# Graph layer: neighbour maximum, linear attention mixer and top-two expert routing

A Trainium2 kernel in Tile, and a series of changes to it. Each change is traced through the code, then its result is given.

The edges, ordered by destination, lie as 128 lanes by 782 columns: four slices of 240, 161, 228 and 126 columns and a tail of 27. GpSimd gathers neighbour rows into windows of pool `win`, VectorE folds running maxima over them, and TensorE transposes serve the scan that carries a maximum from lane to lane. `token_tile` then normalises and routes each tile; `Stream` runs the experts on dispatched rows of groups 0 to 2, `combine` gathers the results back, and tile 0 goes through all eight experts in `dense_tile`. These parts are generators whose yields on a tick clock fix the order in which the code is traced; Tile supplies semaphores and slots, and `move` chains each plain transfer behind the one before. `bad` counts broken assumptions, and a nonzero count sends the kernel into a general path.

## The inputs

The reference program's inputs, by name, type and shape:

~~~text
x: float32 [3125, 256]
src: int32 [100000]
dst: int32 [100000]
L0_gnn_theta_w: float32 [256, 256]
L0_gnn_theta_b: float32 [256]
L0_gnn_phi_w: float32 [256, 256]
L0_gnn_phi_b: float32 [256]
L0_mix_w_qkv: float32 [1536, 256]
L0_mix_w_out: float32 [256, 512]
L0_mix_b_out: float32 [256]
L0_ffn_Wr: float32 [256, 8]
L0_ffn_br: float32 [8]
L0_ffn_ln_g: float32 [8, 256]
L0_ffn_ln_b: float32 [8, 256]
L0_ffn_W1: float32 [8, 256, 1024]
L0_ffn_b1: float32 [8, 1024]
L0_ffn_W2: float32 [8, 1024, 256]
L0_ffn_b2: float32 [8, 256]
~~~

## The kernel

This version passes the check below. Parts that the changes do not touch are left out, as marked.

~~~python
from contextlib import ExitStack
import concourse.bass as bass
import concourse.tile as tile
from concourse import mybir
from concourse._compat import with_exitstack
from concourse.masks import make_identity
F32 = mybir.dt.float32
BF16 = mybir.dt.bfloat16
I32 = mybir.dt.int32
I16 = mybir.dt.int16
U32 = mybir.dt.uint32
AF = mybir.ActivationFunctionType
OP = mybir.AluOpType
AX = mybir.AxisListType
PSUM = bass.MemoryType.PSUM
DRAM = bass.MemoryType.DRAM
P = 128
N = 3125
NT = 25
NP = NT * P
TAIL = N - (NT - 1) * P
D = 256
NE = 100000
T = 782
EP = P * T
HEADS, DH = 8, 64
INNER = HEADS * DH
E = 8
H = 1024
FC = H // P
DENSE = (5, 6, 7, 0, 1, 2, 3, 4)
SM = 4 + FC
EPS = 1e-5
NEG = -1.0e38
GROUPS = ((12, 25), (6, 12), (1, 6), (0, 1))
STEPS = (240, 161, 228, 126)
CAPS = (512, 256, 256)
G = len(GROUPS)
COL = [sum(STEPS[:g]) for g in range(G + 1)]
FIRST = 4
REST = T - COL[G]
W = 8
WN = 5
KEPT = 6
LAG, STORED, PER_MIX = 6, 4, 6
PER_TILE = (5, 7, 4)
TICK = 1.25
ROWS = 256
KEYS = 391
KR = EP // KEYS
DUMP = NP
MAGIC = 1597463007.0
@with_exitstack
def gps_layer(ctx: ExitStack, tc: tile.TileContext, x, src, dst, thetaT, phiT, gbias, wq, wkvT,
              woT, bout, wr, br, small, w12, b2, out):
    nc = tc.nc
    keep = ctx.enter_context(tc.tile_pool(name="keep", bufs=1))
    dram = ctx.enter_context(tc.tile_pool(name="dram", bufs=1, space=DRAM))
    clock = {"now": 0.0, "edges": 0, "tasks": 0, "pe": 0.0}
    def on_pe(us):
        clock["pe"] = max(clock["pe"], clock["now"]) + us / TICK
    def row_index(ap):
        return bass.IndirectOffsetOnAxis(ap=ap, axis=0)
    issued = []
    ahead = []
    def behind(now):
        for a in now:
            for b in ahead:
                tc.add_manual_dep(a.ins, b.ins.name, mybir.DependencyInfo(
# ... lines 70 to 73 left out
    def move(queue, to, of):
        now = queue.dma_start(to, of)
        if moved:
            tc.add_manual_dep(now.ins, moved[-1].ins.name, mybir.DependencyInfo(
                mybir.DependencyClass.NoSync, mybir.DependencyReason.DATA), reason="issue order")
        moved[:] = [now]
    def gather(to, table, index):
        got = nc.gpsimd.indirect_dma_start(out=to, out_offset=None, in_=table, in_offset=row_index(index))
        behind([got])
# ... lines 83 to 89 left out
    b_d = dram.tile([NP, D], F32, name="b_d")
    s_d = dram.tile([EP + 1, D], F32, name="s_d")
    xs_d = [dram.tile([E * cap + 2 * P * (GROUPS[g][1] - GROUPS[g][0]), D], F32, name=f"xs_d{g}")
            for g, cap in enumerate(CAPS)]
    ys_d = [dram.tile([E * cap + 1, D], F32, name=f"ys_d{g}") for g, cap in enumerate(CAPS)]
    ident = keep.tile([P, P], F32, name="ident")
    make_identity(nc, ident)
    win = ExitStack()
    wide = win.enter_context(tc.tile_pool(name="win", bufs=WN))
    mm = win.enter_context(tc.tile_pool(name="mm", bufs=2, space=PSUM))
    early = ExitStack()
    ea = early.enter_context(tc.tile_pool(name="early", bufs=1))
    apart = keep.tile([P, P], F32, name="apart")
    nc.gpsimd.iota(apart, pattern=[[1, P]], base=0, channel_multiplier=-1, allow_small_or_imprecise_dtypes=True)
    before = keep.tile([P, P], F32, name="before")
    nc.vector.tensor_scalar(before, apart, 0.0, None, op0=OP.is_gt)
    def to_next(pool, apart):
        one_more = pool.tile([P, P], F32, name="one_more")
        nc.vector.tensor_scalar(one_more, apart, -1.0, None, op0=OP.is_equal)
        wraps = pool.tile([P, P], F32, name="wraps")
# ... lines 110 to 112 left out
    one_less = ea.tile([P, P], F32, name="one_less")
    nc.vector.tensor_scalar(one_less, apart, 1.0, None, op0=OP.is_equal)
    wraps_b = ea.tile([P, P], F32, name="wraps_b")
    nc.vector.tensor_scalar(wraps_b, apart, float(1 - P), None, op0=OP.is_equal)
    ones = keep.tile([P, P], F32, name="ones")
    nc.vector.memset(ones, 1.0)
    count = keep.tile([P, E], F32, name="count")
    nc.gpsimd.iota(count, pattern=[[1, E]], base=0, channel_multiplier=0, allow_small_or_imprecise_dtypes=True)
    one_h = keep.tile([P, 1], BF16, name="one_h")
    nc.vector.memset(one_h, 1.0)
    node = keep.tile([P, NT], F32, name="node")
    nc.gpsimd.iota(node, pattern=[[P, NT]], base=0, channel_multiplier=1, allow_small_or_imprecise_dtypes=True)
    lane = node[:, 0:1]
    eps = keep.tile([P, 1], F32, name="eps")
    nc.vector.memset(eps, EPS)
    real = keep.tile([P, 1], F32, name="real")
    nc.vector.tensor_scalar(real, lane, float(TAIL), None, op0=OP.is_lt)
    dstI = ea.tile([P, T], I32, name="dstI")
    srcI = keep.tile([P, T], I32, name="srcI")
    cut = keep.tile([P, T], F32, name="cut")
    x_sb = keep.tile([P, NT, D], F32, name="x_sb")
    SPLIT = GROUPS[0][0]
    xn_lo = keep.tile([P, SPLIT, D], F32, name="xn_lo")
    xn_hi = keep.tile([P, NT - SPLIT, D], F32, name="xn_hi")
    def xn2(i):
        return xn_lo[:, i, :] if i < SPLIT else xn_hi[:, i - SPLIT, :]
# ... lines 139 to 141 left out
    end_i = keep.tile([P, NT], I32, name="end_i")
    to_node = keep.tile([P, G, NT], F32, name="to_node")
    through = keep.tile([P, G, P], BF16, name="through")
    am_w = keep.tile([P, 2, 2 * D], F32, name="am_w")
    bias = keep.tile([1, 2 * D], F32, name="bias")
    wr_sb = keep.tile([P, 2, E], F32, name="wr_sb")
    br_sb = keep.tile([1, E], F32, name="br_sb")
    b2_sb = keep.tile([E, D], F32, name="b2_sb")
    sm = keep.tile([P, SM, E], F32, name="sm")
    table = keep.tile([P, 1], F32, name="table")
    no_edge = keep.tile([P, FIRST, NT], F32, name="no_edge")
    bad = keep.tile([P, 2 * G - 1], F32, name="bad")
    share = keep.tile([P, 2, NT], F32, name="share")
    slot_i = keep.tile([P, 2, NT], I32, name="slot_i")
    from_i = keep.tile([P, 2, NT], I32, name="from_i")
    full = keep.tile([P, E], F32, name="full")
    nc.vector.memset(bad, 0.0)
    def rows_of(of, g):
        n = STEPS[g] if g < G else REST
        return of[P * COL[g]:P * (COL[g] + n)].rearrange("(p t) -> p t", t=n)
    x_rows = x[0:(NT - 1) * P].rearrange("(i p) d -> p i d", p=P)
    def load_x():
        nc.vector.memset(x_sb[:, NT - 1, :], 0.0)
        for i0 in range(0, NT - 1, 6):
            move(nc.sync, x_sb[:, i0:i0 + 6, :], x_rows[:, i0:i0 + 6, :])
        move(nc.sync, x_sb[0:TAIL, NT - 1, :], x[(NT - 1) * P:N])
    def moments(pool, of, n):
        st = pool.tile([P, nc.vector.BN_STATS_DIM], F32, name=f"st{n}")
        nc.vector.bn_stats(st, of)
        mv = pool.tile([P, nc.vector.BN_AGGR_DIM], F32, name=f"mv{n}")
        nc.vector.bn_aggr(mv, st)
        return mv[:, 0:1], mv[:, 1:2]
    def normalize(to, of, mean, rs):
        nc.vector.tensor_scalar(to, of, mean, rs, op0=OP.subtract, op1=OP.mult)
    def norm_stages(work, ps, i, wb=None, b_rows=None, held=None):
        mean, var = moments(work, x_sb[:, i, :], 0)
        rs = work.tile([P, 1], F32, name="rs")
# ... lines 179 to 181 left out
        xn = work.tile([P, D], F32, name="xn")
        normalize(xn, x_sb[:, i, :], mean, rs)
        tr = ps.tile([P, 2, P], F32, name="tr")
# ... lines 185 to 189 left out
        if wb is not None:
            bp = ps.tile([P, D], F32, name="bp")
# ... lines 192 to 194 left out
            if i % 5 == 0:
                held["bt"] = work.tile([P, 5, D], F32, name="bt", bufs=2)
# ... lines 197 to 205 left out
    def search(pool, work, ps, flat):
        table = flat.rearrange("(r t) -> r t", t=KEYS)
        ends = work.tile([P, 2], I32, name="ends")
        with nc.allow_non_contiguous_dma(reason="one edge of each run"):
            for k in range(2):
                move(nc.sync, ends[:, k:k + 1], table[k * P:(k + 1) * P, KEYS - 1:KEYS])
        ends_f = work.tile([P, 2], F32, name="ends_f")
        nc.vector.tensor_copy(ends_f, ends)
        row = work.tile([P, NP], I16, name="row")
        nc.gpsimd.iota(row, pattern=[[1, NP]], base=0, channel_multiplier=0)
        past_p = ps.tile([P, NT, 2], F32, name="past_p")
        for k in range(2):
            past = work.tile([P, NP], BF16, name="past")
            nc.vector.tensor_scalar(past, row, ends_f[:, k:k + 1], None, op0=OP.is_le)
            for i in range(NT):
                nc.tensor.matmul(past_p[:, i, k:k + 1], past[:, i * P:(i + 1) * P], one_h, start=True, stop=True)
        run = pool.tile([P, NT], F32, name="run")
        nc.vector.tensor_reduce(run, past_p, AX.X, OP.add)
        keys = {}
        def fetch():
            run_i = pool.tile([P, NT], I32, name="run_i")
            nc.vector.tensor_copy(run_i, run)
            for i in reversed(range(NT)):
                keys[i] = pool.tile([P, KEYS], I32, name=f"keys{i}")
                gather(keys[i], table, run_i[:, i:i + 1])
        return run, keys, fetch
    def places(pool, ps, run, keys, bound, following):
        upto = pool.tile([P, NT + 1], F32, name="upto")
        nc.vector.memset(upto[:, NT:NT + 1], 0.0)
        for i in reversed(range(NT)):
            hit = pool.tile([P, KEYS], BF16, name="hit", bufs=2)
# ... lines 237 to 240 left out
        next_p = ps.tile([P, NT], F32, name="mm")
# ... lines 242 to 244 left out
        has = pool.tile([P, NT], F32, name="has")
# ... lines 246 to 250 left out
    def borders(pool, ps, firsts, lasts, ok, following):
        n = len(firsts)
        fl = pool.tile([P, 2, n + 1], F32, name="fl")
# ... lines 254 to 258 left out
        next_p = ps.tile([P, n], F32, name="mm")
# ... lines 260 to 262 left out
        to = pool.tile([P, n], F32, name="to")
        nc.vector.tensor_tensor(to, fl[:, 1, 0:n], next_p, OP.not_equal)
        nc.vector.tensor_scalar(to, to, ok, None, op0=OP.mult)
        valid = pool.tile([P, n], F32, name="valid")
        nc.vector.tensor_scalar(valid, fl[:, 1, 0:n], 0.0, None, op0=OP.is_ge)
        nc.vector.tensor_tensor(to, to, valid, OP.mult)
        dump = pool.tile([P, 1], F32, name="dump")
# ... lines 270 to 275 left out
        new = pool.tile([P, P], F32, name="new")
        rows = pool.tile([P, 2, P], F32, name="rows")
        for g in range(n):
            rows_p = ps.tile([P, 2, P], F32, name="mm")
# ... lines 280 to 286 left out
            rows = pool.tile([P, 2, P], F32, name="rows")
# ... lines 288 to 291 left out
            nc.vector.tensor_scalar(through[:, g, :], through[:, g, :], NEG, None, op0=OP.mult)
    def cuts(dstI, lo, hi):
        nc.vector.tensor_tensor(cut[:, lo + 1:hi], dstI[:, lo + 1:hi], dstI[:, lo:hi - 1], OP.not_equal)
        nc.vector.tensor_scalar(cut[:, lo + 1:hi], cut[:, lo + 1:hi], NEG, None, op0=OP.mult)
    def fold(g, j, t, last):
        if last is not None:
            nc.vector.scalar_tensor_tensor(g[:, j, :], last, cut[:, t:t + 1], g[:, j, :], op0=OP.add, op1=OP.max)
        return g[:, j, :]
    def carry(pool, ps, g, last, chain, carried):
        lt_p = ps.tile([P, 2, P], F32, name="mm")
        for c in range(2):
            nc.tensor.transpose(lt_p[:, c, :], last[:, c * P:(c + 1) * P], ident)
        on_pe(0.7)
        yield 3
        st = pool.tile([P, 2, P], F32, name="ct", bufs=2)
        for c in range(2):
            nc.vector.tensor_tensor_scan(st[:, c, :], through[:, g, :], lt_p[:, c, :],
                                         chain[0][:, c, P - 1:P] if chain else 0.0, op0=OP.add, op1=OP.max)
        chain[:] = [st]
        yield 2
        cr_p = ps.tile([P, D], F32, name="mm")
        for c in range(2):
            nc.tensor.transpose(cr_p[:, c * P:(c + 1) * P], st[:, c, :], ident)
        on_pe(0.7)
        yield 3
        cr = pool.tile([P, D + 1], F32, name=f"cr{g}", bufs=1)
        nc.vector.memset(cr[:, D:D + 1], 1.0)
        nc.vector.tensor_copy(cr[:, 0:D], cr_p)
        carried[g] = cr
    def last_rows(work, i, table):
        r1 = work.tile([P, D], F32, name="r1", bufs=4)
        gather(r1, table, end_i[:, i:i + 1])
        return r1
    def without_edges(ps, i):
        am = ps.tile([P, 2 * D], F32, name="mm")
# ... lines 327 to 334 left out
    def roots(work, v):
        y = work.tile([P, 2], F32, name="root")
        nc.vector.tensor_scalar(y.bitcast(I32), v.bitcast(I32), -0.5, MAGIC, op0=OP.mult, op1=OP.add)
        nc.vector.tensor_scalar(v, v, -0.5, None, op0=OP.mult)
        for _ in range(3):
            t = work.tile([P, 2], F32, name="root_t")
            nc.vector.tensor_mul(t, y, y)
            nc.vector.tensor_mul(t, t, v)
            nc.vector.scalar_tensor_tensor(y, t, 1.5, y, op0=OP.add, op1=OP.mult)
        return y
    def token_tile(work, ps, i, r1, slices, carried, top, top_i, newton=False, then=None,
                   also=None, at_once=False):
        xi = x_sb[:, i, :]
        def after(ticks):
            return min(ticks, 2) if at_once else ticks
        picks = []
        for g in slices:
            picks.append(work.tile([P, P], F32, name="oh", bufs=G))
            nc.vector.tensor_scalar(picks[-1], apart, to_node[:, g, i:i + 1], None, op0=OP.is_equal)
        yield after(3)
        if also is not None:
            while "rows" not in also:
                yield 0.5
            nc.vector.tensor_max(r1, r1, also["rows"])
            nc.vector.tensor_max(r1[0:FIRST, :], r1[0:FIRST, :], also["first"])
        r2 = ps.tile([P, D + 1], F32, name="am")
        for k, g in enumerate(slices):
            while g not in carried:
                yield 1
            nc.tensor.matmul(r2, picks[k], carried[g], start=(k == 0), stop=(k == len(slices) - 1))
        on_pe(0.65 * len(slices))
        yield after(3)
        none = work.tile([P, 1], F32, name="none")
# ... lines 368 to 374 left out
        rs = work.tile([P, 2], F32, name="rs1")
# ... lines 376 to 385 left out
        off = work.tile([P, 1], F32, name="off")
        nc.vector.scalar_tensor_tensor(off, mean, -1.0, rs[:, 0:1], op0=OP.mult, op1=OP.mult)
        xt = work.tile([P, D], F32, name="xt")
        nc.scalar.activation(xt, xi, AF.Identity, bias=off, scale=rs[:, 0:1])
        if then:
            both = work.tile([P, 1], F32, name="both")
            nc.vector.tensor_mul(both, rs[:, 0:1], rs[:, 1:2])
            normalize(xn2(i), xi, mean, both)
            then()
        else:
            nc.scalar.activation(xn2(i), xt, AF.Copy, scale=rs[:, 1:2])
        yield after(3)
        tr = ps.tile([P, 2, P], F32, name="mm")
# ... lines 399 to 402 left out
        xtT = work.tile([P, 2, P], F32, name="xtT", bufs=1)
        nc.scalar.copy(xtT, tr)
        yield after(2)
        lg = ps.tile([P, E], F32, name="mm")
# ... lines 407 to 410 left out
        yield after(4)
        nc.vector.max(top, lg)
        nc.vector.max_index(top_i, top, lg)
    def shares(ro, i0, i1, top, top_i, made, wait=0):
        nt = i1 - i0
        s0, s1 = share[:, 0, i0:i1], share[:, 1, i0:i1]
        nc.vector.tensor_sub(s1, top[:, :, 0], top[:, :, 1])
        if not wait:
            nc.scalar.activation(s1, s1, AF.Tanh, scale=0.5)
        which = ro.tile([P, nt, 2], F32, name="which")
        nc.vector.tensor_copy(which, top_i[:, :, 0:2])
        pick = ro.tile([P, 2, nt, E], F32, name="pick")
        for k in range(2):
            nc.vector.tensor_tensor(pick[:, k], which[:, :, k:k + 1].to_broadcast([P, nt, E]),
                                    count[:, None, :].to_broadcast([P, nt, E]), OP.is_equal)
        made.append(pick)
        if wait:
            yield wait
            nc.scalar.activation(s1, s1, AF.Tanh, scale=0.5)
        yield 3
        nc.vector.tensor_scalar(s0, s1, 0.5, 0.5, op0=OP.mult, op1=OP.add)
        nc.vector.tensor_scalar(s1, s1, -0.5, 0.5, op0=OP.mult, op1=OP.add)
    def slots(ro, ps, g, half, i0, i1, pick, taken):
        first, cap = GROUPS[g][0], CAPS[g]
        of_group = (GROUPS[g][1] - first) * P
        nt = i1 - i0
        took = ro.tile([P, nt, E], F32, name="took")
        nc.vector.tensor_add(took, pick[:, 0], pick[:, 1])
        if i1 == NT:
            nc.vector.tensor_scalar(took[:, nt - 1, :], took[:, nt - 1, :], real, None, op0=OP.mult)
        cnt_p = ps.tile([P, 2, nt, E], F32, name="mm")
        nc.tensor.matmul(cnt_p[:, 0], before, took, start=True, stop=True)
        nc.tensor.matmul(cnt_p[:, 1], ones, took, start=True, stop=True)
        goes_on = ro.tile([P, E, nt], F32, name="goes_on")
        nc.vector.memset(goes_on, 1.0)
        nc.vector.memset(goes_on[:, :, 0:1], 0.0)
        yield 3
        tot = ro.tile([P, E, nt], F32, name="tot")
        nc.vector.tensor_copy(tot, cnt_p[:, 1].rearrange("p i e -> p e i"))
        upto = ro.tile([P, E, nt], F32, name="upto_e")
        if taken:
            nc.vector.tensor_copy(upto[:, :, 0], tot[:, :, 0])
            nc.vector.tensor_add(tot[:, :, 0], tot[:, :, 0], taken[-1])
        all_in = ro.tile([P, E, nt], F32, name=f"all_in{half}")
        nc.vector.tensor_tensor_scan(all_in.rearrange("p e i -> p (e i)"), goes_on.rearrange("p e i -> p (e i)"),
                                     tot.rearrange("p e i -> p (e i)"), 0.0, op0=OP.mult, op1=OP.add)
        if taken:
            nc.vector.tensor_copy(tot[:, :, 0], upto[:, :, 0])
        taken.append(all_in[:, :, nt - 1])
        nc.vector.tensor_sub(upto, all_in, tot)
        rank = ro.tile([P, nt, E], F32, name="rank")
        nc.vector.tensor_tensor(rank, cnt_p[:, 0], upto.rearrange("p e i -> p i e"), OP.add)
        over = ro.tile([P, nt, E], F32, name="over")
        nc.vector.tensor_scalar(over, rank, float(cap), None, op0=OP.is_ge)
        lost = ro.tile([P, nt, E], F32, name="lost")
        nc.vector.tensor_tensor(lost, over, took, OP.mult)
        nc.vector.tensor_reduce(bad[:, 1 + 2 * g + half:2 + 2 * g + half], lost.rearrange("p i e -> p (i e)"), AX.X, OP.add)
        yield 1
        base = ro.tile([P, E], F32, name="base")
        nc.vector.tensor_scalar(base, count, float(cap), None, op0=OP.mult)
        nc.vector.tensor_tensor(rank, rank, base[:, None, :].to_broadcast([P, nt, E]), OP.add)
        dump = ro.tile([P, nt], F32, name="dump2")
        nc.vector.tensor_scalar(dump, node[:, i0:i1], float(E * cap - first * P), None, op0=OP.add)
        away = ro.tile([P, nt, E], F32, name="away")
        nc.vector.tensor_tensor(away, dump[:, :, None].to_broadcast([P, nt, E]), rank, OP.subtract)
        nc.vector.tensor_tensor(away, away, over, OP.mult)
        nc.vector.tensor_tensor(rank, rank, away, OP.add)
        yield 1
        mine = ro.tile([P, 2, nt, E], F32, name="mine")
        nc.vector.tensor_tensor(mine, pick, rank[:, None, :, :].to_broadcast([P, 2, nt, E]), OP.mult)
        slot_f = ro.tile([P, 2, nt], F32, name="slot_f")
        nc.vector.tensor_reduce(slot_f, mine, AX.X, OP.add)
        nc.vector.tensor_scalar(from_i[:, :, i0:i1], slot_f, float(E * cap), None, op0=OP.min)
        out2 = ro.tile([P, nt], F32, name="out2")
        nc.vector.tensor_scalar(out2, slot_f[:, 1, :], float(E * cap), float(of_group), op0=OP.is_ge, op1=OP.mult)
        nc.vector.tensor_tensor(slot_f[:, 1, :], slot_f[:, 1, :], out2, OP.add)
        nc.vector.tensor_copy(slot_i[:, :, i0:i1], slot_f)
    def rows_in(i):
        return P if i < NT - 1 else TAIL
    HALF = FC * D
    def first_of(w):
        return w.rearrange("p (c f k) -> p c f k", c=2, f=FC)
    def second_of(w):
        return w.rearrange("p (f d) -> p f d", f=FC)
    def load_w(pool, e, queue, parts=None):
        w = pool.tile([P, 2 * HALF], F32, name="w")
# ... lines 497 to 503 left out
    class Units:
        def __init__(self, ps, act, n, whole=False):
            self.ps, self.act, self.n, self.behind, self.whole = ps, act, n, None, whole
        def run(self, e, w1t, xe, w2t, done, between):
            n = self.n
            hT = []
            for f in range(FC):
                hp = self.ps.tile([P, ROWS], F32, name="hp")
                for c in range(2):
                    nc.tensor.matmul(hp[:, 0:n], w1t[:, c, f, :], xe[:, c, 0:n], start=(c == 0), stop=(c == 1))
                hT.append(self.act.tile([P, ROWS], F32, name="hT", bufs=14))
# ... lines 515 to 522 left out
        def second(self, f):
# ... lines 524 to 532 left out
            for k in range(f * per, (f + 1) * per):
                r, q = k // FC, k % FC
                if q == 0:
                    yp[r] = self.ps.tile([P, D], F32, name="yp")
                nc.tensor.matmul(yp[r], hT[q][:, r * P:(r + 1) * P], w2t[:, q, :], start=(q == 0),
                                 stop=(q == FC - 1 and self.whole))
            on_pe(per * 0.43)
        def last(self):
            for f in range(FC + 1):
                self.second(f)
                yield
    def room(least=0.25):
        return max(least, clock["pe"] - clock["now"] - 2)
    class Stream:
# ... lines 547 to 551 left out
        def add(self, g):
            self.lots += [(g, e, h) for e in range(E) for h in range(CAPS[g] // ROWS)]
        def two(self, what, v):
# ... lines 555 to 557 left out
            return rows.rearrange("(k p s) d -> p k s d", p=P, k=1 if one else 2)
        def at(self, to):
            return xn_hi[:, 4 * to:4 * to + 4, :]
        def as_two(self, rows, v):
            return rows.rearrange("p (k s) d -> p k s d", k=1 if CAPS[self.lots[2 * v][0]] == 2 * ROWS else 2)
# ... lines 563 to 566 left out
        def turn(self, u):
            if ("xs", u // 2) in self.held and ("tr", u) not in self.held:
                tr = self.held["tr", u] = self.ps.tile([P, 2, ROWS], F32, name="trf", bufs=1)
# ... lines 570 to 574 left out
        def scaled(self, u):
            if ("tr", u) in self.held and ("xe", u) not in self.held:
                e = self.lots[u][1]
                xe = self.held["xe", u] = self.act.tile([P, 2, ROWS], F32, name="xe")
                for c in range(2):
                    nc.scalar.activation(xe[:, c, :], self.held["tr", u][:, c, :], AF.Identity,
                                         bias=sm[:, 2 + c, e:e + 1], scale=sm[:, c, e:e + 1])
# ... lines 582 to 587 left out
        def go(self):
# ... lines 589 to 593 left out
            while True:
                if u == len(self.lots):
                    for _ in units.last():
                        yield room()
                    units.behind = None
                    if not self.open:
                        break
                    if G - 3 in self.through:
                        nc.scalar.activation(table, eps, AF.Sqrt)
                    while u == len(self.lots):
                        yield 1
                if ("xe", u) not in self.held:
                    self.rows(u // 2)
                    yield 8
# ... lines 608 to 613 left out
                if u % 2 == 0:
                    ys = self.at(2) if v % 2 else self.act.tile([P, 4, D], F32, name="ys", bufs=1)
                def done(r, yp, u=u, ys=ys):
                    g, e, h = self.lots[u]
                    nc.tensor.matmul(yp, ident[0:E, e:e + 1].to_broadcast([E, P]), b2_sb, start=False, stop=True)
                    nc.scalar.copy(ys[:, u % 2 * 2 + r, :], yp)
                    if u % 2 and r:
                        move(nc.scalar, self.two(ys_d, u // 2), self.as_two(ys, u // 2))
                        if u + 1 == len(self.lots) or self.lots[u + 1][0] != g:
                            self.through.add(g)
# ... lines 624 to 637 left out
            for k in range(3):
                dense_w[DENSE[k]] = self.held["w", q - 2 + k]
            dense_half(0, 1, xn_hi[:, 0:FC, :].rearrange("p i d -> p (i d)"), nc.scalar)
            clock["through"] = True
    def spread(pool, i, pick):
        by = pool.tile([P, 2, E], F32, name="by", bufs=1)
        for k in range(2):
            nc.vector.tensor_scalar(by[:, k, :], pick[:, k, 0, :], share[:, k, i:i + 1], None, op0=OP.mult)
        nc.vector.tensor_add(full, by[:, 0, :], by[:, 1, :])
    def dense_tile(act, ps, mm, i, shared, w, next_w, order=range(E), ready=None):
        tr = mm.tile([P, 2, P], F32, name="mm")
        for c in range(2):
            nc.tensor.transpose(tr[:, c, :], xn2(i)[:, c * P:(c + 1) * P], ident)
        xT = act.tile([P, 2, P], F32, name="xT", bufs=1)
        nc.vector.tensor_copy(xT, tr)
        held = {}
        yield 1
        def scaled(k):
            if k < E:
                e = order[k]
                held["xe", e] = act.tile([P, 2, ROWS], F32, name="xe")
                for c in range(2):
                    nc.vector.tensor_scalar(held["xe", e][:, c, 0:P], xT[:, c, :], sm[:, c, e:e + 1],
                                            sm[:, 2 + c, e:e + 1], op0=OP.mult, op1=OP.add)
        while ready is not None and "through" not in ready:
            yield 1
        scaled(0)
        o = act.tile([P, D], F32, name="o", bufs=1)
        def second_bias():
            bt_p = mm.tile([E, P], F32, name="mm")
            nc.tensor.transpose(bt_p, full, ident)
            bt = act.tile([E, P], F32, name="bt", bufs=1)
            nc.vector.tensor_copy(bt, bt_p)
            held["bt"] = bt
        def add_bias():
            bb = mm.tile([P, D], F32, name="mm")
            nc.tensor.matmul(bb, held["bt"], b2_sb, start=True, stop=True)
            nc.vector.tensor_add(x_sb[:, i, :], x_sb[:, i, :], bb)
        units = Units(ps, act, P, True)
        for k, e in enumerate(order):
            def done(r, yp, k=k, e=e):
                if k == 0:
                    nc.vector.tensor_scalar(o, yp, full[:, e:e + 1], None, op0=OP.mult)
                else:
                    nc.vector.scalar_tensor_tensor(o, yp, full[:, e:e + 1], o, op0=OP.mult, op1=OP.add)
            between = {1: lambda k=k: scaled(k + 1)}
            if k == 1:
                between.update({3: second_bias, 5: add_bias})
            if k > 1:
                between[1] = lambda k=k: (next_w(k - 2), scaled(k + 1))
            while k == 1 and not shared:
                yield 1
            for _ in units.run(e, w[e][0], held["xe", e], w[e][1], done, between):
                yield 1
        nc.vector.tensor_add(o, o, x_sb[:, i, :])
        for _ in units.last():
            yield 1
        n = rows_in(i)
        move(nc.sync, out[i * P:i * P + n, :], o[0:n])
# ... lines 697 to 699 left out
    ET = mybir.EngineType
# ... lines 701 to 703 left out
    work = first.enter_context(tc.tile_pool(name="first", bufs=3))
    once = first.enter_context(tc.tile_pool(name="once", bufs=1))
    ps1 = first.enter_context(tc.tile_pool(name="first_p", bufs=2, space=PSUM))
    ps0 = first.enter_context(tc.tile_pool(name="past_p", bufs=1, space=PSUM))
    wb = once.tile([P, 2, D], F32, name="wb")
    move(nc.scalar, am_w[:, :, 0:D], thetaT.rearrange("(c p) o -> p c o", p=P))
    move(nc.scalar, wb, phiT.rearrange("(c p) o -> p c o", p=P))
    run, keys, run_keys = search(ea, once, ps0, dst)
    load_x()
    nc.vector.tensor_sub(wb, wb, am_w[:, :, 0:D])
    for g in range(G + 1):
        of_slice = slice(COL[g], COL[g + 1] if g < G else T)
        move(nc.sync, srcI[:, of_slice], rows_of(src, g))
        move(nc.sync, dstI[:, of_slice], rows_of(dst, g))
# ... lines 718 to 722 left out
    ea = early.enter_context(tc.tile_pool(name="early2", bufs=1))
    wkv = ea.tile([P, 2, 2 * INNER], F32, name="wkv")
    move(nc.scalar, wkv, wkvT.rearrange("(c p) e -> p c e", p=P))
    mixp = early.enter_context(tc.tile_pool(name="mix", bufs=2))
    p1 = early.enter_context(tc.tile_pool(name="p1", bufs=1, space=PSUM))
    p2 = early.enter_context(tc.tile_pool(name="p2", bufs=2, space=PSUM))
    wq_sb = ea.tile([P, INNER // P, D], F32, name="wq_sb")
    wo_sb = ea.tile([P, INNER // P, D], F32, name="wo_sb")
    ok = ea.tile([P, 1], F32, name="ok")
    cuts(dstI, 0, STEPS[0])
    def loads():
        am_b = ea.tile([1, 3 * D], F32, name="am_b")
# ... lines 735 to 740 left out
        low = ea.tile([1, D], F32, name="low")
        nc.vector.memset(low, NEG)
        zero = ea.tile([P, 1, D], F32, name="zero")
# ... lines 744 to 759 left out
    def order():
        for g in range(1, G):
            cuts(dstI, COL[g], COL[g + 1])
            yield 1
        n = G + 1
        fl = ea.tile([P, 2, n + 1], F32, name="fl")
        for g in range(n):
            end = COL[g + 1] if g < G else T
            nc.vector.tensor_copy(fl[:, 0, g:g + 1], dstI[:, COL[g]:COL[g] + 1])
            nc.vector.tensor_copy(fl[:, 1, g + 1:g + 2], dstI[:, end - 1:end])
        nc.vector.memset(fl[:, 1, 0:1], float(N))
        yield 1
        prev_p = mm.tile([P, n], F32, name="mm")
        nc.tensor.matmul(prev_p, one_less, fl[:, 1, 1:n + 1], start=True, stop=False)
        nc.tensor.matmul(prev_p, wraps_b, fl[:, 1, 0:n], start=False, stop=True)
        rises = ea.tile([P, T - 1], BF16, name="rises")
        nc.vector.tensor_tensor(rises, dstI[:, 1:T], dstI[:, 0:T - 1], OP.is_gt)
        yield 1
        nc.vector.tensor_reduce(bad[:, 0:1], rises, AX.X, OP.add)
        yield 1
        flag = ea.tile([P, 2 * n], F32, name="flag")
        nc.vector.memset(flag[:, n:n + 1], 0.0)
        nc.vector.tensor_tensor(flag[:, 0:n], fl[:, 0, 0:n], prev_p, OP.is_gt)
        for g in range(1, n):
            nc.vector.tensor_scalar(flag[:, n + g:n + g + 1], fl[:, 0, g:g + 1],
                                    float(GROUPS[g - 1][0] * P if g < G else FIRST), None, op0=OP.is_ge)
        rise = ea.tile([P, 1], F32, name="rise")
        nc.vector.tensor_reduce(rise, flag, AX.X, OP.add)
        nc.vector.tensor_add(bad[:, 0:1], bad[:, 0:1], rise)
        yield 1
        all_p = mm.tile([P, 1], F32, name="mm")
# ... lines 791 to 801 left out
    def first_nodes():
        part = ea.tile([P, REST], I32, name="part")
        nc.vector.tensor_scalar(part, srcI[:, COL[G]:T], P - 1, None, op0=OP.bitwise_and)
        low = ea.tile([P, REST], F32, name="of_lane")
        nc.vector.tensor_scalar(low, part, lane, None, op0=OP.subtract)
        part = ea.tile([P, REST], I32, name="part")
        nc.vector.tensor_scalar(part, srcI[:, COL[G]:T], 7, None, op0=OP.logical_shift_right)
        high = ea.tile([P, REST], F32, name="of_tile")
# ... lines 810 to 814 left out
        for t0 in range(0, REST, some):
            n = min(some, REST - t0)
            ones_of = []
            for name, at, width in (("lanes", low, P), ("tiles", high, FIRST * NT)):
                ones_of.append(ea.tile([P, some, width], BF16, name=name))
# ... lines 820 to 822 left out
            count_p = mm.tile([P, FIRST * NT], F32, name="mm")
# ... lines 824 to 831 left out
    dots_p = p1.tile([P, 4, P], F32, name="dots_p")
    def mixer_weights():
        wm = ea.tile([P, 2 * 2 * HEADS], F32, name="wm")
# ... lines 835 to 838 left out
    def mixer(i):
        kv = p2.tile([P, 2, INNER], F32, name="kv")
# ... lines 841 to 845 left out
        sq = mixp.tile([P, 2 * HEADS, DH], F32, name="sq")
        nc.scalar.activation(sq, kv.rearrange("p k (h e) -> p (k h) e", e=DH), AF.Square)
        vn = mixp.tile([P, INNER], F32, name="vn")
        nc.scalar.copy(vn, kv[:, 1, :])
        yield 3
        var = mixp.tile([P, 2 * HEADS], F32, name="var")
        nc.vector.tensor_reduce(var, sq, AX.X, OP.add)
        yield 2
        rs = mixp.tile([P, 2 * HEADS], F32, name="rsk")
# ... lines 855 to 857 left out
        both = mixp.tile([P, HEADS], F32, name="both")
        nc.vector.tensor_mul(both, rs[:, 0:HEADS], rs[:, HEADS:2 * HEADS])
        kn = mixp.tile([P, HEADS, DH], F32, name="kn")
# ... lines 861 to 867 left out
    def mixer_product():
        yield 6
        dt = ea.tile([P, 4, P], F32, name="dt")
# ... lines 871 to 875 left out
        gs = ea.tile([P, 4, D], F32, name="gs")
        for r in range(4):
            gp = mm.tile([P, D], F32, name="mm")
# ... lines 879 to 881 left out
        for c in range(2):
            mp = mm.tile([P, D], F32, name="mm")
# ... lines 884 to 887 left out
    tasks = []
    def start(task, at=None):
        clock["tasks"] += 1
        tasks.append([clock["now"] if at is None else at, clock["tasks"], task])
    def tick():
        while True:
# ... lines 894 to 897 left out
            before_it = len(issued)
            wait = next(one[2], None)
            if wait is None:
                tasks.remove(one)
            else:
                one[0] += wait
            clock["now"] += len(issued) - before_it
    late = ExitStack()
    at_hand = {}
    chain = []
    def open_late():
        early.close()
        for name, n in (("tok", 2), ("route", 1), ("wts", 3), ("act", 2), ("first", 1)):
            at_hand[name] = late.enter_context(tc.tile_pool(name=name, bufs=n))
        at_hand["ffp"] = late.enter_context(tc.tile_pool(name="ffp", bufs=2, space=PSUM))
        at_hand["amp"] = late.enter_context(tc.tile_pool(name="amp", bufs=1, space=PSUM))
        at_hand["ffn"] = Stream(at_hand["wts"], at_hand["act"], at_hand["ffp"])
        start(at_hand["ffn"].go())
    class Both:
        def tile(self, shape, dt, name):
            return (at_hand["amp"] if name == "am" else mm).tile(shape, dt, name=name)
    both_ps = Both()
    carried = {}
    routed = set()
    def routed_tile(i, *args, **also):
        yield from token_tile(at_hand["tok"], both_ps, i, *args, **also)
        routed.add(i)
    def dispatch(g, half, i0, i1, top, top_i, taken):
# ... lines 926 to 928 left out
        yield 1
        made = []
        at = i0 - GROUPS[g][0]
        rest = shares(ro, i0, i1, top[:, at:at + i1 - i0, :], top_i[:, at:at + i1 - i0, :], made,
                      15 if g == G - 2 and half == 0 else 0)
        start(rest, clock["now"] + next(rest))
        yield from slots(ro, mm, g, half, i0, i1, made[0], taken)
        yield 3 if g == G - 2 else 9
        put = []
        for i in range(i0, i1):
# ... lines 939 to 942 left out
    def group(g):
        i0, i1 = GROUPS[g]
        ro = at_hand["route"]
        top = ro.tile([P, i1 - i0, E], F32, name="top")
        top_i = ro.tile([P, i1 - i0, E], U32, name="top_i")
        rows = s_d[0:1 + P * COL[g + 1], :]
        slices = range(g + 1)
        start(carry(at_hand["tok"], mm, g, clock["last"], chain, carried), clock["now"] + (2 if g == G - 1 else 0))
        yield STORED if g < G - 1 else 0
        if g == G - 1:
            shared = []
            dense = dense_tile(at_hand["act"], at_hand["ffp"], mm, 0, shared, dense_w, next_dense,
                               DENSE, clock)
            start(routed_tile(0, last_rows(at_hand["tok"], 0, rows), slices, carried, top[:, 0, :], top_i[:, 0, :],
                              newton=True, then=lambda: start(dense), also=ends, at_once=True))
            while 0 not in routed:
                yield 1
            made = []
            yield from shares(ro, 0, 1, top, top_i, made)
            spread(at_hand["act"], 0, made[0])
            shared.append(True)
# ... lines 964 to 966 left out
        half = (i0 + i1 + 1) // 2
        waiting = [dispatch(g, 0, i0, half, top, top_i, taken), dispatch(g, 1, half, i1, top, top_i, taken)]
        for one in waiting:
            start(one)
        for i in range(i0, i1):
            start(routed_tile(i, last_rows(at_hand["tok"], i, rows), slices, carried, top[:, i - i0, :],
                              top_i[:, i - i0, :], newton=g == 1, at_once=g == G - 2))
            yield PER_TILE[g]
        if g == 0:
            start(rest_without_edges())
        while any(t[2] is one for t in tasks for one in waiting):
            yield 1
        yield 5
# ... lines 980 to 988 left out
    odd = keep.tile([1, 1], I32, name="odd")
    def verdict():
        sum_p = mm.tile([1, 2 * G - 1], F32, name="mm")
        nc.tensor.matmul(sum_p, ones[:, 0:1], bad, start=True, stop=True)
        yield 4
        odd_f = keep.tile([1, 1], F32, name="odd_f")
        nc.vector.tensor_reduce(odd_f, sum_p, AX.X, OP.add)
        nc.vector.tensor_copy(odd, odd_f)
    def rest_without_edges():
        for i in (*range(6, 12), *range(1, 6), 0):
            start(without_edges(mm, i))
            yield 4
    dense_w = {}
    def dense_half(e, k, to, queue=nc.sync):
        move(queue, to, w12[e, :, k * HALF:(k + 1) * HALF])
        dense_w.setdefault(e, {})[k] = (first_of, second_of)[k](to)
# ... lines 1005 to 1009 left out
    def first_maxima():
# ... lines 1011 to 1018 left out
        for i in range(NT):
            bring(i + 1)
            b = xn_lo[:, SPLIT - 2 + i % 2, :]
            for k in range(FIRST):
                if i == 0:
                    nc.vector.tensor_scalar(of_k[:, k, :], b, no_edge[:, k, 0:1], None, op0=OP.add)
                else:
                    nc.vector.scalar_tensor_tensor(of_k[:, k, :], b, no_edge[:, k, i:i + 1], of_k[:, k, :], op0=OP.add,
                                                   op1=OP.max)
                yield 1.4
        most = at_hand["first"].tile([P, 2, FIRST], F32, name="most")
        for c in range(2):
            tr = mm.tile([P, FIRST, P], F32, name="mm")
            for k in range(FIRST):
                nc.tensor.transpose(tr[:, k, :], of_k[:, k, c * P:(c + 1) * P], ident)
            on_pe(1.2)
# ... lines 1035 to 1037 left out
        rows_p = mm.tile([FIRST, 2, P], F32, name="mm")
# ... lines 1039 to 1042 left out
        ends["first"] = at_hand["first"].tile([FIRST, D], F32, name="first")
        nc.vector.tensor_copy(ends["first"], rows_p.rearrange("k c p -> k (c p)"))
    def end_ones(j):
        return xn_lo[:, SPLIT - KEPT // 2:SPLIT, :].rearrange("p i (c k) -> p (i c) k", k=P)[:, j, :]
    def last_ends():
        g = G - 1
        tok = at_hand["tok"]
        end_f = tok.tile([P, 1], F32, name="end_f", bufs=1)
        nc.vector.tensor_copy(end_f, end_i[:, 0:1])
        run_at = tok.tile([P, 1], F32, name="run_at", bufs=1)
        nc.vector.tensor_scalar(run_at, lane, float(STEPS[g]), None, op0=OP.mult)
        yield 2
        row_p = mm.tile([P, P], F32, name="mm")
# ... lines 1056 to 1058 left out
        row = tok.tile([P, P], F32, name="end_row", bufs=1)
# ... lines 1060 to 1064 left out
        here_p = mm.tile([P, 1], F32, name="mm")
# ... lines 1066 to 1069 left out
        none = tok.tile([P, 1], F32, name="none_here", bufs=1)
# ... lines 1071 to 1073 left out
    def pick_ends(j, rows):
        if j == 0:
            ends["p"] = at_hand["amp"].tile([P, D + 1], F32, name="am")
        nc.tensor.matmul(ends["p"][:, 0:D], end_ones(j), rows, start=(j == 0), stop=(j == KEPT - 1))
        on_pe(0.5)
        if j == KEPT - 1:
            yield 1.5
            ends["rows"] = at_hand["tok"].tile([P, D], F32, name="kept", bufs=1)
            nc.scalar.activation(ends["rows"], ends["p"][:, 0:D], AF.Identity, bias=ends["none"])
        yield 1
    def combine(g, i, nt):
        y = wide.tile([P, W, D], F32, name="g")
        rows = [y[:, k * (W // 2):k * (W // 2) + nt, :] for k in range(2)]
        for t in range(nt):
            for k in range(2):
                gather(rows[k][:, t, :], ys_d[g][:], from_i[:, k, i + t:i + t + 1])
            yield 1
        yield 10
        while "shared" not in clock:
            yield 1
        for t in range(nt):
            for k, also in enumerate((x_sb[:, i + t, :], rows[0][:, t, :])):
                nc.vector.scalar_tensor_tensor(rows[k][:, t, :], rows[k][:, t, :], share[:, k, i + t:i + t + 1], also,
                                               op0=OP.mult, op1=OP.add)
            yield 1
        n = rows_in(i)
        to = out[i * P:i * P + n] if nt == 1 else out[i * P:(i + nt) * P].rearrange("(t p) d -> p t d", p=P)
        move(nc.sync, to, rows[1][0:n, 0, :] if nt == 1 else rows[1])
    def combines(g):
        i0, i1 = GROUPS[g]
        whole = i1 - (i1 == NT)
        for i in range(i0, whole, W // 2):
            nt = min(W // 2, whole - i)
            start(combine(g, i, nt))
            yield 2 * nt
            if g == 0 and i == i0 + W // 2:
                while "shared" not in clock:
                    yield 1
                yield 6
                for k in range(2):
                    dense_half(1, k, wide.tile([P, HALF], F32, name="g"))
        if i1 == NT:
            start(combine(g, NT - 1, 1))
            yield 2
    def finale():
        for g in range(G - 1):
            while g not in at_hand["ffn"].through:
                yield 1
            yield from combines(g)
# ... lines 1123 to 1164 left out
    for g in range(G):
        for w, (t0, n) in enumerate(starts(g)):
            wins[g, w] = wide.tile([P, W, D], F32, name="g")
# ... lines 1168 to 1183 left out
    with tc.If(wrong > 0), tc.tile_pool(name="general", bufs=1) as ge:
        flat_d = dram.tile([EP], I32, name="flat_d")
        dstI = ge.tile([P, T], I32, name="dstI")
        with tc.tile_pool(name="sort", bufs=1) as so, tc.tile_pool(name="sort_w", bufs=2) as sw, \
                tc.tile_pool(name="sort_p", bufs=1, space=PSUM) as ps:
            LOW = 64
            rec = so.tile([P, T, 2], I32, name="rec")
            raw = so.tile([P, T], I32, name="raw")
            nc.sync.dma_start(raw, dst.rearrange("(p t) -> p t", p=P))
            nc.vector.tensor_scalar(rec[:, :, 0], raw, -1.0, float(N - 1), op0=OP.mult, op1=OP.add)
            raw = so.tile([P, T], I32, name="raw")
            nc.sync.dma_start(raw, src.rearrange("(p t) -> p t", p=P))
            nc.vector.tensor_copy(rec[:, :, 1], raw)
            digit = so.tile([P, T], I32, name="digit")
            key = so.tile([P, T], F32, name="key")
            all1 = so.tile([P, T], F32, name="all1")
            nc.vector.memset(all1, 1.0)
            pos = so.tile([P, T], F32, name="pos")
            posI = so.tile([P, T], I32, name="posI")
            num = so.tile([P, LOW], F32, name="num")
            for step in range(2):
# ... lines 1205 to 1211 left out
                for v in range(kinds):
                    eq = sw.tile([P, T], F32, name="eq")
                    nc.vector.tensor_scalar(eq, key, float(v), None, op0=OP.is_equal)
                    nc.vector.tensor_reduce(num[:, v:v + 1], eq, AX.X, OP.add)
                pre_p = ps.tile([P, LOW], F32, name="pre_p")
                nc.tensor.matmul(pre_p[:, 0:kinds], before, num[:, 0:kinds], start=True, stop=True)
                tot_p = ps.tile([P, LOW], F32, name="tot_p")
                nc.tensor.matmul(tot_p[:, 0:kinds], ones, num[:, 0:kinds], start=True, stop=True)
                tot = sw.tile([P, LOW], F32, name="tot")
                nc.vector.tensor_copy(tot[:, 0:kinds], tot_p[:, 0:kinds])
                base = sw.tile([P, LOW], F32, name="base")
# ... lines 1223 to 1228 left out
                for v in range(kinds):
                    eq = sw.tile([P, T], F32, name="eq")
                    nc.vector.tensor_scalar(eq, key, float(v), None, op0=OP.is_equal)
                    run_ = sw.tile([P, T], F32, name="run")
# ... lines 1233 to 1236 left out
                rec_d = dram.tile([EP, 2], I32, name=f"rec_d{step}")
# ... lines 1238 to 1244 left out
        with tc.tile_pool(name="again", bufs=1) as ag, tc.tile_pool(name="again_w", bufs=2) as aw, \
                tc.tile_pool(name="again_mm", bufs=2, space=PSUM) as ps, \
                tc.tile_pool(name="again_p", bufs=1, space=PSUM) as ps1:
# ... lines 1248 to 1251 left out
            yes = ag.tile([P, 1], F32, name="yes")
# ... lines 1253 to 1260 left out
            for t0 in range(0, T, W):
                n = min(W, T - t0)
                g = aw.tile([P, W, D], F32, name="g")
# ... lines 1264 to 1270 left out
        with tc.tile_pool(name="all", bufs=2) as al, tc.tile_pool(name="all_w", bufs=2) as aw, \
                tc.tile_pool(name="all_p", bufs=2, space=PSUM) as ps, \
                tc.tile_pool(name="all_mm", bufs=1, space=PSUM) as pm:
            for i in range(NT):
                top = al.tile([P, 1, E], F32, name="top")
                top_i = al.tile([P, 1, E], U32, name="top_i")
# ... lines 1277 to 1287 left out
def kernel(x, src, dst, L0_gnn_theta_w, L0_gnn_theta_b, L0_gnn_phi_w, L0_gnn_phi_b, L0_mix_w_qkv,
# ... lines 1289 to 1318 left out
    args = [nc.dram_tensor(k, v.shape, mybir.dt.from_np(v.dtype), kind="ExternalInput").ap()
            for k, v in arrays.items()]
    args.append(nc.dram_tensor("out", (N, D), F32, kind="ExternalOutput").ap())
# ... lines 1322 to 1325 left out
~~~

## The check

Each version is built for the chip and then run in the instruction-level simulator with its race detector on. The run must end, and the outputs must be finite and agree with the reference within bounds. A version can fail by a data race (a PSUM bank conflict among them), a semaphore race, a deadlock, NaN or inf, wrong values, a read of memory that it has not written, or a refusal by the build. The simulator fills memory that was never written with NaN and refuses most reads of bytes that still belong to an earlier tile. Tile gives a tile its slot at its first write; tiles of one tag take their slots in the order in which the code first writes them, while other ready work may be reordered; a deadlock over slots is found when the kernel is built.

## Change 1, to the kernel above

This one passes the check and is taken as given; some later changes start from it.

~~~diff
--- before.py
+++ after.py
@@ -343,8 +343,9 @@
             nc.vector.scalar_tensor_tensor(y, t, 1.5, y, op0=OP.add, op1=OP.mult)
         return y
     def token_tile(work, ps, i, r1, slices, carried, top, top_i, newton=False, then=None,
-                   also=None, at_once=False):
+                   also=None):
         xi = x_sb[:, i, :]
+        at_once = then is not None
         def after(ticks):
             return min(ticks, 2) if at_once else ticks
         picks = []
@@ -954,7 +955,7 @@
             dense = dense_tile(at_hand["act"], at_hand["ffp"], mm, 0, shared, dense_w, next_dense,
                                DENSE, clock)
             start(routed_tile(0, last_rows(at_hand["tok"], 0, rows), slices, carried, top[:, 0, :], top_i[:, 0, :],
-                              newton=True, then=lambda: start(dense), also=ends, at_once=True))
+                              newton=True, then=lambda: start(dense), also=ends))
             while 0 not in routed:
                 yield 1
             made = []
@@ -970,7 +971,7 @@
             start(one)
         for i in range(i0, i1):
             start(routed_tile(i, last_rows(at_hand["tok"], i, rows), slices, carried, top[:, i - i0, :],
-                              top_i[:, i - i0, :], newton=g == 1, at_once=g == G - 2))
+                              top_i[:, i - i0, :], newton=g == 1))
             yield PER_TILE[g]
         if g == 0:
             start(rest_without_edges())
~~~

## Change 2, on top of change 1

This one passes the check and is taken as given; some later changes start from it.

~~~diff
--- before.py
+++ after.py
@@ -28,7 +28,7 @@
 E = 8
 H = 1024
 FC = H // P
-DENSE = (5, 6, 7, 0, 1, 2, 3, 4)
+DENSE = (5, 6, 7, 1, 0, 2, 3, 4)
 SM = 4 + FC
 EPS = 1e-5
 NEG = -1.0e38
@@ -347,7 +347,7 @@
         xi = x_sb[:, i, :]
         at_once = then is not None
         def after(ticks):
-            return min(ticks, 2) if at_once else ticks
+            return min(ticks, 1) if at_once else ticks
         picks = []
         for g in slices:
             picks.append(work.tile([P, P], F32, name="oh", bufs=G))
@@ -412,12 +412,11 @@
         yield after(4)
         nc.vector.max(top, lg)
         nc.vector.max_index(top_i, top, lg)
-    def shares(ro, i0, i1, top, top_i, made, wait=0):
+    def shares(ro, i0, i1, top, top_i, made):
         nt = i1 - i0
         s0, s1 = share[:, 0, i0:i1], share[:, 1, i0:i1]
         nc.vector.tensor_sub(s1, top[:, :, 0], top[:, :, 1])
-        if not wait:
-            nc.scalar.activation(s1, s1, AF.Tanh, scale=0.5)
+        nc.scalar.activation(s1, s1, AF.Tanh, scale=0.5)
         which = ro.tile([P, nt, 2], F32, name="which")
         nc.vector.tensor_copy(which, top_i[:, :, 0:2])
         pick = ro.tile([P, 2, nt, E], F32, name="pick")
@@ -425,9 +424,6 @@
             nc.vector.tensor_tensor(pick[:, k], which[:, :, k:k + 1].to_broadcast([P, nt, E]),
                                     count[:, None, :].to_broadcast([P, nt, E]), OP.is_equal)
         made.append(pick)
-        if wait:
-            yield wait
-            nc.scalar.activation(s1, s1, AF.Tanh, scale=0.5)
         yield 3
         nc.vector.tensor_scalar(s0, s1, 0.5, 0.5, op0=OP.mult, op1=OP.add)
         nc.vector.tensor_scalar(s1, s1, -0.5, 0.5, op0=OP.mult, op1=OP.add)
@@ -599,8 +595,6 @@
                     units.behind = None
                     if not self.open:
                         break
-                    if G - 3 in self.through:
-                        nc.scalar.activation(table, eps, AF.Sqrt)
                     while u == len(self.lots):
                         yield 1
                 if ("xe", u) not in self.held:
@@ -930,8 +924,7 @@
         yield 1
         made = []
         at = i0 - GROUPS[g][0]
-        rest = shares(ro, i0, i1, top[:, at:at + i1 - i0, :], top_i[:, at:at + i1 - i0, :], made,
-                      15 if g == G - 2 and half == 0 else 0)
+        rest = shares(ro, i0, i1, top[:, at:at + i1 - i0, :], top_i[:, at:at + i1 - i0, :], made)
         start(rest, clock["now"] + next(rest))
         yield from slots(ro, mm, g, half, i0, i1, made[0], taken)
         yield 3 if g == G - 2 else 9
@@ -948,7 +941,7 @@
         top_i = ro.tile([P, i1 - i0, E], U32, name="top_i")
         rows = s_d[0:1 + P * COL[g + 1], :]
         slices = range(g + 1)
-        start(carry(at_hand["tok"], mm, g, clock["last"], chain, carried), clock["now"] + (2 if g == G - 1 else 0))
+        start(carry(at_hand["tok"], mm, g, clock["last"], chain, carried))
         yield STORED if g < G - 1 else 0
         if g == G - 1:
             shared = []
@@ -971,7 +964,7 @@
             start(one)
         for i in range(i0, i1):
             start(routed_tile(i, last_rows(at_hand["tok"], i, rows), slices, carried, top[:, i - i0, :],
-                              top_i[:, i - i0, :], newton=g == 1))
+                              top_i[:, i - i0, :], newton=g > 0))
             yield PER_TILE[g]
         if g == 0:
             start(rest_without_edges())
@@ -1026,7 +1019,7 @@
                 else:
                     nc.vector.scalar_tensor_tensor(of_k[:, k, :], b, no_edge[:, k, i:i + 1], of_k[:, k, :], op0=OP.add,
                                                    op1=OP.max)
-                yield 1.4
+                yield 2
         most = at_hand["first"].tile([P, 2, FIRST], F32, name="most")
         for c in range(2):
             tr = mm.tile([P, FIRST, P], F32, name="mm")
@@ -1107,10 +1100,7 @@
             nt = min(W // 2, whole - i)
             start(combine(g, i, nt))
             yield 2 * nt
-            if g == 0 and i == i0 + W // 2:
-                while "shared" not in clock:
-                    yield 1
-                yield 6
+            if g == 0 and i == i0:
                 for k in range(2):
                     dense_half(1, k, wide.tile([P, HALF], F32, name="g"))
         if i1 == NT:
~~~

## Change 3, on top of change 1

~~~diff
--- before.py
+++ after.py
@@ -712,10 +712,9 @@
     run, keys, run_keys = search(ea, once, ps0, dst)
     load_x()
     nc.vector.tensor_sub(wb, wb, am_w[:, :, 0:D])
-    for g in range(G + 1):
-        of_slice = slice(COL[g], COL[g + 1] if g < G else T)
-        move(nc.sync, srcI[:, of_slice], rows_of(src, g))
-        move(nc.sync, dstI[:, of_slice], rows_of(dst, g))
+    for g in range(G):
+        move(nc.sync, srcI[:, COL[g]:COL[g + 1]], rows_of(src, g))
+        move(nc.sync, dstI[:, COL[g]:COL[g + 1]], rows_of(dst, g))
     run_keys()
     b_rows = b_d.rearrange("(i p) d -> p i d", p=P)
     b_held = {}
@@ -762,28 +761,26 @@
         for g in range(1, G):
             cuts(dstI, COL[g], COL[g + 1])
             yield 1
-        n = G + 1
-        fl = ea.tile([P, 2, n + 1], F32, name="fl")
-        for g in range(n):
-            end = COL[g + 1] if g < G else T
+        fl = ea.tile([P, 2, G + 1], F32, name="fl")
+        for g in range(G):
             nc.vector.tensor_copy(fl[:, 0, g:g + 1], dstI[:, COL[g]:COL[g] + 1])
-            nc.vector.tensor_copy(fl[:, 1, g + 1:g + 2], dstI[:, end - 1:end])
+            nc.vector.tensor_copy(fl[:, 1, g + 1:g + 2], dstI[:, COL[g + 1] - 1:COL[g + 1]])
         nc.vector.memset(fl[:, 1, 0:1], float(N))
         yield 1
-        prev_p = mm.tile([P, n], F32, name="mm")
-        nc.tensor.matmul(prev_p, one_less, fl[:, 1, 1:n + 1], start=True, stop=False)
-        nc.tensor.matmul(prev_p, wraps_b, fl[:, 1, 0:n], start=False, stop=True)
+        prev_p = mm.tile([P, G], F32, name="mm")
+        nc.tensor.matmul(prev_p, one_less, fl[:, 1, 1:G + 1], start=True, stop=False)
+        nc.tensor.matmul(prev_p, wraps_b, fl[:, 1, 0:G], start=False, stop=True)
         rises = ea.tile([P, T - 1], BF16, name="rises")
         nc.vector.tensor_tensor(rises, dstI[:, 1:T], dstI[:, 0:T - 1], OP.is_gt)
         yield 1
         nc.vector.tensor_reduce(bad[:, 0:1], rises, AX.X, OP.add)
         yield 1
-        flag = ea.tile([P, 2 * n], F32, name="flag")
-        nc.vector.memset(flag[:, n:n + 1], 0.0)
-        nc.vector.tensor_tensor(flag[:, 0:n], fl[:, 0, 0:n], prev_p, OP.is_gt)
-        for g in range(1, n):
-            nc.vector.tensor_scalar(flag[:, n + g:n + g + 1], fl[:, 0, g:g + 1],
-                                    float(GROUPS[g - 1][0] * P if g < G else FIRST), None, op0=OP.is_ge)
+        flag = ea.tile([P, 2 * G], F32, name="flag")
+        nc.vector.memset(flag[:, G:G + 1], 0.0)
+        nc.vector.tensor_tensor(flag[:, 0:G], fl[:, 0, 0:G], prev_p, OP.is_gt)
+        for g in range(1, G):
+            nc.vector.tensor_scalar(flag[:, G + g:G + g + 1], fl[:, 0, g:g + 1], float(GROUPS[g - 1][0] * P), None,
+                                    op0=OP.is_ge)
         rise = ea.tile([P, 1], F32, name="rise")
         nc.vector.tensor_reduce(rise, flag, AX.X, OP.add)
         nc.vector.tensor_add(bad[:, 0:1], bad[:, 0:1], rise)
~~~

The change stops loading the last `REST` columns of `srcI` and `dstI`, and makes `order` compare slice borders over `G` slices in place of `G + 1`. Two things are to be checked: whether every column that `rises` and `first_nodes` read up to `T` has been written, and whether `bad` still catches every edge order that the fast path cannot handle, the border at `COL[G]` included.

`COL[G]` is 240 + 161 + 228 + 126 = 755 and `T` is 782, so the shortened loop loads columns 0 to 754 of `srcI` and `dstI` and skips 27. `order` still runs `nc.vector.tensor_tensor(rises, dstI[:, 1:T], dstI[:, 0:T - 1], OP.is_gt)`. Its first operand spans columns 1 to 781, and 755 to 781 of them have had no load. The copies into `fl` in front of it now end at column 754, so `rises` is the line of `order` that reaches the gap.

`first_nodes` reads `srcI[:, COL[G]:T]`, the same gap in the other tile. The comparison in `order` takes only `dstI`, so it meets unwritten columns without waiting for `first_nodes`.

As for `bad`, the removed flags were those that compared the tail's lane borders and tested its destinations against `FIRST`. The 3456 tail entries lose both tests. That loss could show only through a finished count, and the count is built from `rises`, whose operand is already unwritten.

Verdict: it reads memory that it has not written, or goes out of bounds.

Result: the version read memory that it had not written, or went out of bounds.

~~~text
RuntimeError: Attempt to read data for sbuf tensor dstI_106 (id: 19) accessed memory that's partially uninitialized
~~~

## Change 4, on top of change 1

~~~diff
--- before.py
+++ after.py
@@ -28,7 +28,7 @@
 E = 8
 H = 1024
 FC = H // P
-DENSE = (5, 6, 7, 0, 1, 2, 3, 4)
+DENSE = (5, 6, 7, 1, 0, 2, 3, 4)
 SM = 4 + FC
 EPS = 1e-5
 NEG = -1.0e38
@@ -1116,7 +1116,14 @@
         if i1 == NT:
             start(combine(g, NT - 1, 1))
             yield 2
+    def in_windows():
+        while "shared" not in clock:
+            yield 1
+        yield 4
+        for k in range(2):
+            dense_half(1, k, wide.tile([P, HALF], F32, name="g"))
     def finale():
+        start(in_windows())
         for g in range(G - 1):
             while g not in at_hand["ffn"].through:
                 yield 1
~~~

The change moves expert 1 ahead of expert 0 in `DENSE` and adds a task `in_windows` that loads expert 1 into two `wide` tiles, beside the load already in `combines`. Two things are to be checked: whether each slot of tag `g` is released by work not queued behind the `dense_half` load that takes it, and whether `dense_w[1]` holds both halves when `dense_tile` reaches expert 1.

Tag `g` has `WN` = 5 slots. `combines(0)` starts the combines of tiles 12 and 16 and then polls the flag itself, so at most two combines hold slots when `in_windows`, four ticks after the flag, takes two more. That is four of five. `combines` loads its own pair after `yield 6`: the first half takes the fifth slot, and the second needs one release.

The earlier pair supplies it. If `dense_w[1]` is replaced before expert 1 is looked up, that pair has no accessor but its own loads, which precede in the chain of `move`. Otherwise expert 1's matmuls free it, and they use no weights loaded behind the waiting transfer. Stores of `combine` that stand behind that transfer are not needed.

`dense_half` fills `dense_w[1]` in a loop over `k` without a yield, so the entry is absent or whole. `dense_tile` holds `k == 1` until `shared`, then takes experts 6 and 7 through `units.run`, `FC` = 8 blocks each, before it looks up `w[1][0]`. Sixteen blocks follow the flag, the first load only four ticks.

Verdict: it passes the check.

Result: the version passed the check.

## Change 5, on top of change 1

~~~diff
--- before.py
+++ after.py
@@ -347,7 +347,7 @@
         xi = x_sb[:, i, :]
         at_once = then is not None
         def after(ticks):
-            return min(ticks, 2) if at_once else ticks
+            return min(ticks, 1) if at_once else ticks
         picks = []
         for g in slices:
             picks.append(work.tile([P, P], F32, name="oh", bufs=G))
@@ -357,7 +357,6 @@
             while "rows" not in also:
                 yield 0.5
             nc.vector.tensor_max(r1, r1, also["rows"])
-            nc.vector.tensor_max(r1[0:FIRST, :], r1[0:FIRST, :], also["first"])
         r2 = ps.tile([P, D + 1], F32, name="am")
         for k, g in enumerate(slices):
             while g not in carried:
@@ -389,6 +388,7 @@
         xt = work.tile([P, D], F32, name="xt")
         nc.scalar.activation(xt, xi, AF.Identity, bias=off, scale=rs[:, 0:1])
         if then:
+            nc.scalar.activation(table, eps, AF.Gelu)
             both = work.tile([P, 1], F32, name="both")
             nc.vector.tensor_mul(both, rs[:, 0:1], rs[:, 1:2])
             normalize(xn2(i), xi, mean, both)
~~~

The change caps tile 0's waits in `token_tile` at one tick, removes the maximum with `also["first"]`, and adds a Gelu activation into `table`. Two things are to be checked: whether the maxima of nodes 0 to `FIRST - 1` still include the edges from column `COL[G]` on, and whether the added activation overwrites nothing that later code reads as data, `table` included.

The slices end at `COL[G]` = 755, and tile 0's rows come from `s_d[0:1 + P * COL[g + 1], :]`, which for the last group is the end of those slices. `also["rows"]` holds the kept rows of the last slice, and `carried` holds slices 0 to 3. The tail of 128 × 27 = 3456 entries is in none of them. `EP` exceeds `NE` by 96, so at least 3360 real edges lie there, and on the fast path `order` has tested that their destinations are below `FIRST` = 4.

Their maxima are built by `first_maxima` and end in `ends["first"]`. The removed `tensor_max` on `r1[0:FIRST, :]` was where that tile entered the result. Now the nodes with edges in the tail take a maximum over a part of their edges; by the descending order, a node below the first one in the tail loses all of its edges.

The added activation reads `eps` and writes the one-column `table` of `keep`; `normalize` behind it takes `mean` and `both`. The shorter waits keep both polling loops. The rows of `out` for the nodes with edges in the tail are computed from incomplete maxima.

Verdict: it gives wrong values.

Result: the version gave wrong values.

~~~text
output 0 (3125, 256): relative error 3.936e-02 (under 2e-2 is asked for); farthest at (1, 25): 2.1563496589660645 for 7.297370910644531
~~~

## Change 6, on top of change 2

~~~diff
--- before.py
+++ after.py
@@ -389,6 +389,7 @@
         xt = work.tile([P, D], F32, name="xt")
         nc.scalar.activation(xt, xi, AF.Identity, bias=off, scale=rs[:, 0:1])
         if then:
+            nc.scalar.activation(table, eps, AF.Gelu)
             both = work.tile([P, 1], F32, name="both")
             nc.vector.tensor_mul(both, rs[:, 0:1], rs[:, 1:2])
             normalize(xn2(i), xi, mean, both)
@@ -634,6 +635,7 @@
                 dense_w[DENSE[k]] = self.held["w", q - 2 + k]
             dense_half(0, 1, xn_hi[:, 0:FC, :].rearrange("p i d -> p (i d)"), nc.scalar)
             clock["through"] = True
+            nc.scalar.activation(table, eps, AF.Sqrt)
     def spread(pool, i, pick):
         by = pool.tile([P, 2, E], F32, name="by", bufs=1)
         for k in range(2):
~~~

The change adds two activations that write `table` from `eps`: a Gelu in `token_tile` when `then` is given, and a Sqrt after `clock["through"]` is set. Two things are to be checked: whether no code takes the contents of `table` as data, and whether the Sqrt, traced after `dense_half` on the scalar queue, waits for nothing that depends on work queued behind it.

Both added lines name `table` as output and `eps` as input. This `table` is the `[P, 1]` tile of `keep`. Four functions read something of the same name, but `gather` has it as a parameter, `scatter` takes it from its own argument `rows`, `search` binds `table = flat.rearrange("(r t) -> r t", t=KEYS)`, and `last_rows` receives `rows`, a view of `s_d`. `eps` keeps its value from `nc.vector.memset(eps, EPS)`, and `normalize` after the Gelu takes `mean` and `both`. The Trainium skill's page "ScalarE: Activation LUTs" says that the back end places a table load before each activation that needs one, so a Gelu in between leaves other functions their own table.

The Sqrt follows `dense_half(0, 1, ...)` on the scalar queue and `clock["through"] = True`. It needs `eps`, set at the start, and the preceding write of `table`, made on its own engine. It can wait with the transfer in front of it, but it frees no slot and sets no flag. Neither line yields or calls `on_pe`, so the ticks, and with them the traced order of gathers, moves and first writes, are those of the version it starts from.

Verdict: it passes the check.

Result: the version passed the check.

## Change 7, on top of change 2

~~~diff
--- before.py
+++ after.py
@@ -941,6 +941,8 @@
         top_i = ro.tile([P, i1 - i0, E], U32, name="top_i")
         rows = s_d[0:1 + P * COL[g + 1], :]
         slices = range(g + 1)
+        while g == G - 1 and g - 1 not in at_hand["ffn"].through:
+            yield 0.5
         start(carry(at_hand["tok"], mm, g, clock["last"], chain, carried))
         yield STORED if g < G - 1 else 0
         if g == G - 1:
@@ -948,7 +950,7 @@
             dense = dense_tile(at_hand["act"], at_hand["ffp"], mm, 0, shared, dense_w, next_dense,
                                DENSE, clock)
             start(routed_tile(0, last_rows(at_hand["tok"], 0, rows), slices, carried, top[:, 0, :], top_i[:, 0, :],
-                              newton=True, then=lambda: start(dense), also=ends))
+                              then=lambda: start(dense), also=ends))
             while 0 not in routed:
                 yield 1
             made = []
~~~

The change makes `group(G - 1)` wait until `at_hand["ffn"].through` contains `G - 2` before it starts `carry`, and computes tile 0's roots without `newton`. Two things are to be checked: whether the `combine` gathers now traced before tile 0's `last_rows` can get slots of tag `g` without waiting for `clock["shared"]`, and whether `Stream.go` adds `G - 2` without needing anything from the waiting group.

`combines(0)` writes tag `g` in this order: the combine of tile 12, two halves of expert 1, the combines of tiles 16 and 20. That is five tiles on `WN` = 5 slots. `combine(0, 24, 1)` is the sixth. All four combines stop at `while "shared" not in clock`, while `group(G - 1)` waits for `Stream`.

After the flag, the combine with `nt` = 1 traces its store after one `yield 1`, those with `nt` = 4 after four. `move` ties each transfer to `moved[-1]`, so the stores of 12, 16 and 20 stand behind tile 24's store. That store needs tile 24's gathers, and these need a slot. The two halves stay until `dense_tile` passes expert 1; it needs tile 0's normalised rows, these need `r1`, and `behind` ties that gather to the combine gathers ahead of it. The sixth tile needs one release, and all five wait for the sixth.

`Stream.go` needs nothing of the waiting group: `done` of the last lot of group 2 calls `self.through.add(g)`. Tracing therefore ends, with the circle among the slots.

Verdict: it deadlocks.

Result: the version deadlocked.

~~~text
DeadlockException: Deadlock detected!
Tile g_9293 (needed by I-9296, InstDMACopy from kernel.py::81) is waiting for a slot of tag 'g' (without tag= or offset=, a tile's tag is its name) of pool 'win' (bufs=5); all of that tag's slots are held by g_9101, g_9158, g_9160, g_9170, g_9230.
If the tiles on a line above must be live at the same time, raise bufs= for their tag or give some of them another tag.
  line 1315, in kernel: with tile.TileContext(nc) as tc:
~~~

## Change 8, on top of change 2

~~~diff
--- before.py
+++ after.py
@@ -654,8 +654,6 @@
                 for c in range(2):
                     nc.vector.tensor_scalar(held["xe", e][:, c, 0:P], xT[:, c, :], sm[:, c, e:e + 1],
                                             sm[:, 2 + c, e:e + 1], op0=OP.mult, op1=OP.add)
-        while ready is not None and "through" not in ready:
-            yield 1
         scaled(0)
         o = act.tile([P, D], F32, name="o", bufs=1)
         def second_bias():
@@ -668,6 +666,8 @@
             bb = mm.tile([P, D], F32, name="mm")
             nc.tensor.matmul(bb, held["bt"], b2_sb, start=True, stop=True)
             nc.vector.tensor_add(x_sb[:, i, :], x_sb[:, i, :], bb)
+        while ready is not None and "through" not in ready:
+            yield 1
         units = Units(ps, act, P, True)
         for k, e in enumerate(order):
             def done(r, yp, k=k, e=e):
@@ -706,10 +706,9 @@
     run, keys, run_keys = search(ea, once, ps0, dst)
     load_x()
     nc.vector.tensor_sub(wb, wb, am_w[:, :, 0:D])
-    for g in range(G + 1):
-        of_slice = slice(COL[g], COL[g + 1] if g < G else T)
-        move(nc.sync, srcI[:, of_slice], rows_of(src, g))
-        move(nc.sync, dstI[:, of_slice], rows_of(dst, g))
+    for g in range(G):
+        move(nc.sync, srcI[:, COL[g]:COL[g + 1]], rows_of(src, g))
+        move(nc.sync, dstI[:, COL[g]:COL[g + 1]], rows_of(dst, g))
     run_keys()
     b_rows = b_d.rearrange("(i p) d -> p i d", p=P)
     b_held = {}
~~~

The change moves the wait for `through` in `dense_tile` below `scaled(0)`, and stops loading the last `REST` columns of `srcI` and `dstI`. Two things are to be checked: whether every column that `order` and `first_nodes` read up to `T` is written beforehand, and whether `Stream` can run to its end while `dense_tile` holds one of the two `xe` slots of `act`.

The loop now loads columns 0 to `COL[G]` - 1 = 754. `order` still sets `n = G + 1` = 5. Its `cuts` stop at column 754, but its next loop reaches g = 4 with `nc.vector.tensor_copy(fl[:, 0, g:g + 1], dstI[:, COL[g]:COL[g] + 1])`. `COL[4]` is 755, a column without a load, and the copy reads nothing else. The following copy takes column 781, and `rises` takes the whole gap. `first_nodes` has the same 27 columns missing in `srcI`, and `order` needs nothing from it to reach its own copy.

For `xe`, `act` has two slots. `scaled(0)` now takes one before `through`, and it stays held until expert 5's matmuls. `Stream` goes on with the other: a lot's `xe` is released by that lot's own first-layer matmuls, which never read the next lot's `xe`. One slot can therefore carry it to `clock["through"] = True`.

That place holds. `order` belongs to the `early` pools, which `open_late` closes before `act` exists, so the unwritten column is read first.

Verdict: it reads memory that it has not written, or goes out of bounds.

Result: the version read memory that it had not written, or went out of bounds.

~~~text
RuntimeError: Attempt to read data for sbuf tensor dstI_106 (id: 19) accessed memory that's uninitialized
~~~
